# First trips taken out of the register loops on the Scalar and Vector engines: the edge scatter and the node-table phase

A Trainium2 kernel in raw Bass, reviewed for correctness before it was run.

## The reference

~~~python
import numpy as np
import jax
import jax.numpy as jnp
def _softmax(x, axis=-1):
    return jax.nn.softmax(x, axis=axis)
def _gelu(x):
    return jax.nn.gelu(x, approximate=True)
def _silu(x):
    return jax.nn.silu(x)
def _sigmoid(x):
    return jax.nn.sigmoid(x)
def _layernorm(x, axis=-1, eps=1e-05):
    m = jnp.mean(x, axis=axis, keepdims=True)
    v = jnp.var(x, axis=axis, keepdims=True)
    return (x - m) / jnp.sqrt(v + eps)
def _scatter_add(tgt, idx, src, axis=0):
    return tgt.at[idx].add(src)
def _segment_sum(src, seg, n):
    return jax.ops.segment_sum(src, seg, n)
kernel_name = 'mk_gnn_preln_d1_gnn_r8_954763'
def setup_inputs(seed: int=0):
    np.random.seed(seed)
    _w = jnp.asarray
    def _rec_inputs():
        import jax
        import jax.numpy as jnp
        _gk = jax.random.key(seed)
        x = -0.000202 + 1 * jax.random.normal(jax.random.fold_in(_gk, 1), (12500, 128), jnp.float32)
        src = jax.random.randint(jax.random.fold_in(_gk, 2), (400000,), 0, 12500, jnp.int32)
        dst = jax.random.randint(jax.random.fold_in(_gk, 3), (400000,), 0, 12500, jnp.int32)
        _o = jnp.argsort(dst, stable=True)
        src = src[_o]
        dst = dst[_o]
        return (x, src, dst)
    x, src, dst = _rec_inputs()
    def _L0_gnn_setup():
        import jax, jax.numpy as jnp
        import numpy as np
        N_NODES = 6250
        N_EDGES = 100000
        DIM = 128
        BN_EPS = 1e-05
        key = jax.random.key(seed)
        ks = jax.random.split(key, 12)
        d = DIM
        s = 1.0 / np.sqrt(d)
        x = jax.random.normal(ks[0], (N_NODES, d), dtype=jnp.float32)
        edge_index = jax.random.randint(ks[1], (2, N_EDGES), 0, N_NODES, dtype=jnp.int64)
        W_msg = jax.random.uniform(ks[2], (d, d), jnp.float32, -s, s)
        b_msg = jax.random.uniform(ks[3], (d,), jnp.float32, -s, s)
        sa = 1.0 / np.sqrt(2 * d)
        W_att = jax.random.uniform(ks[4], (2 * d, 1), jnp.float32, -sa, sa)
        b_att = jax.random.uniform(ks[5], (1,), jnp.float32, -sa, sa)
        W_ih = jax.random.uniform(ks[6], (3 * d, d), jnp.float32, -s, s)
        b_ih = jax.random.uniform(ks[7], (3 * d,), jnp.float32, -s, s)
        W_hh = jax.random.uniform(ks[8], (3 * d, d), jnp.float32, -s, s)
        b_hh = jax.random.uniform(ks[9], (3 * d,), jnp.float32, -s, s)
        gamma = jnp.ones((d,), jnp.float32)
        beta = jnp.zeros((d,), jnp.float32)
        return {'x': x, 'edge_index': edge_index, 'W_msg': W_msg, 'b_msg': b_msg, 'W_att': W_att, 'b_att': b_att, 'W_ih': W_ih, 'b_ih': b_ih, 'W_hh': W_hh, 'b_hh': b_hh, 'gamma': gamma, 'beta': beta}
    _L0_gnn_all = _L0_gnn_setup()
    _L0_gnn_in = {k: v for k, v in _L0_gnn_all.items() if k in ('W_msg', 'b_msg', 'W_att', 'b_att', 'W_ih', 'b_ih', 'W_hh', 'b_hh', 'gamma', 'beta')}
    del _L0_gnn_all
    return {'x': x, 'src': src, 'dst': dst, 'L0_gnn_W_msg': _L0_gnn_in['W_msg'], 'L0_gnn_b_msg': _L0_gnn_in['b_msg'], 'L0_gnn_W_att': _L0_gnn_in['W_att'], 'L0_gnn_b_att': _L0_gnn_in['b_att'], 'L0_gnn_W_ih': _L0_gnn_in['W_ih'], 'L0_gnn_b_ih': _L0_gnn_in['b_ih'], 'L0_gnn_W_hh': _L0_gnn_in['W_hh'], 'L0_gnn_b_hh': _L0_gnn_in['b_hh'], 'L0_gnn_gamma': _L0_gnn_in['gamma'], 'L0_gnn_beta': _L0_gnn_in['beta']}
def reference(x, src, dst, L0_gnn_W_msg, L0_gnn_b_msg, L0_gnn_W_att, L0_gnn_b_att, L0_gnn_W_ih, L0_gnn_b_ih, L0_gnn_W_hh, L0_gnn_b_hh, L0_gnn_gamma, L0_gnn_beta):
    import jax
    import jax.numpy as jnp
    def _L0_gnn_ref(x, edge_index, W_msg, b_msg, W_att, b_att, W_ih, b_ih, W_hh, b_hh, gamma, beta):
        import jax, jax.numpy as jnp
        import numpy as np
        N_NODES = 6250
        N_EDGES = 100000
        DIM = 128
        BN_EPS = 1e-05
        num_nodes, d = x.shape
        src = edge_index[0]
        dst = edge_index[1]
        xs = x[src]
        xd = x[dst]
        att = jax.nn.sigmoid(xs @ W_att[:d] + xd @ W_att[d:] + b_att)
        messages = (xs @ W_msg + b_msg) * att
        aggregated = jax.ops.segment_sum(messages, dst, num_segments=num_nodes)
        gi = aggregated @ W_ih.T + b_ih
        gh = x @ W_hh.T + b_hh
        i_r, i_z, i_n = jnp.split(gi, 3, axis=1)
        h_r, h_z, h_n = jnp.split(gh, 3, axis=1)
        r = jax.nn.sigmoid(i_r + h_r)
        z = jax.nn.sigmoid(i_z + h_z)
        n = jnp.tanh(i_n + r * h_n)
        h_new = (1.0 - z) * n + z * x
        mean = jnp.mean(h_new, axis=0)
        var = jnp.var(h_new, axis=0)
        return gamma * (h_new - mean) * jax.lax.rsqrt(var + BN_EPS) + beta
    edge_index = jnp.stack([src, dst])
    h = jnp.maximum(_layernorm(x, axis=-1), 0.0)
    x = x + _L0_gnn_ref(h, edge_index, L0_gnn_W_msg, L0_gnn_b_msg, L0_gnn_W_att, L0_gnn_b_att, L0_gnn_W_ih, L0_gnn_b_ih, L0_gnn_W_hh, L0_gnn_b_hh, L0_gnn_gamma, L0_gnn_beta)
    return x
_drawn_inputs = setup_inputs
def setup_inputs(seed=0):
    import zlib
    import numpy as np
    out = dict(_drawn_inputs(seed))
    spreads = {'L0_gnn_gamma': (1.0, 0.2), 'L0_gnn_beta': (0.0, 0.1)}
    factors = {'L0_gnn_b_ih': 4.688, 'L0_gnn_b_hh': 4.889}
    for name, (base, spread) in spreads.items():
        noise = np.random.default_rng([zlib.crc32(name.encode()), seed]).standard_normal(out[name].shape)
        drawn = base * np.exp(spread * noise) if base else spread * noise
        out[name] = jnp.asarray(drawn.astype(out[name].dtype))
    for name, factor in factors.items():
        out[name] = (out[name] * factor).astype(out[name].dtype)
    return out
~~~

## The kernel before

This version passed the check below.

Parts that the change does not touch are left out, as marked.

~~~python
from contextlib import ExitStack
import concourse.bass as bass
from concourse import mybir
F32 = mybir.dt.float32
I32 = mybir.dt.int32
U32 = mybir.dt.uint32
ALU = mybir.AluOpType
ACT = mybir.ActivationFunctionType
AX_X = mybir.AxisListType.X
ENGINE = mybir.EngineType
P = 128
SLOTS = 16
RING = 4
LAG = 2
CHUNK = 512
TPC = CHUNK // P
PER_TURN = 4
EPS = 1e-5
BOUNDED = "node ids and counts of blocks: 0 to the number of nodes by their definition"
def up(n, m):
    return -(-n // m) * m
def tiles_of(width):
    return [(j, min(P, width - j * P)) for j in range(-(-width // P))]
def earlier(turn, j, k):
    return (j - k, turn + 1) if j >= k else (j - k + SLOTS, turn)
def uses(turn, b, ring):
    return turn * (PER_TURN // ring) + b // ring
def back(turn, b, k):
    return (turn, b - k) if b >= k else (turn - 1, b - k + PER_TURN)
def wait_reuse(engine, semaphore, times):
    if not (isinstance(times, int) and times == 0):
        engine.wait_ge(semaphore, times)
def gnn_program(nc, x, src, dst, W_msg, b_msg, W_att, b_att, W_ih, b_ih, W_hh, b_hh, gamma, beta, out):
    NODES, D = x.shape
    EDGES = src.shape[0]
    assert D == P and EDGES % P == 0
    TILES = EDGES // P
    ROWS = next(r for r in range(P, 0, -1) if TILES % r == 0)
    COLS = TILES // ROWS
    STEPS = up(TILES, SLOTS)
    TURNS = STEPS // SLOTS
    EXTRA = up((NODES - 1) // P, SLOTS)
    EXTRA_TURNS = EXTRA // SLOTS
    assert EXTRA <= P and 0 < TILES % SLOTS
    ROW = D + 1
    REC = SLOTS + 4
    READY = SLOTS
    PAD = NODES + P
    CHUNKS = -(-NODES // CHUNK)
    LAST = NODES - (CHUNKS - 1) * CHUNK
    FULL_TURNS = (CHUNKS - 1) // PER_TURN
    assert (CHUNKS - 1) % PER_TURN == 0 and FULL_TURNS > 1
    assert COLS == CHUNKS
    BLOCKS = -(-NODES // P)
    X_PARTS = CHUNKS // 5
    LAST_BLOCK = NODES - (BLOCKS - 1) * P
    table = nc.dram_tensor("node_table", (NODES, ROW), F32, kind="Internal").ap()
    hT_dram = nc.dram_tensor("hT_spill", (P, NODES), F32, kind="Internal").ap()
    ex_starts_dram = nc.dram_tensor("extra_starts", (EXTRA, 1), I32, kind="Internal").ap()
    def width_of(c):
        return LAST if isinstance(c, int) and c == CHUNKS - 1 else CHUNK
    with ExitStack() as ctx:
        def sb(name, shape, dt=F32):
            return ctx.enter_context(nc.sbuf_tensor(name, shape, dt))
        def sem(name):
            return ctx.enter_context(nc.semaphore(name))
        def sems(name, n):
            return [sem(f"{name}{i}") for i in range(n)]
        ident = sb("ident", [P, P])
        ones = sb("ones", [P, P])
        before = sb("before", [P, P])
        lane = sb("lane", [P, P])
        lane_p = sb("lane_p", [P, 1])
        eps = sb("eps", [P, 1])
        w_table = sb("w_table", [P, ROW])
        w_att_dst = sb("w_att_dst", [P, 1])
        w_att_dst_wide = sb("w_att_dst_wide", [P, P])
        b_table = sb("b_table", [P, ROW])
        b_att_all = sb("b_att_all", [P, 1])
        gates_nat = sb("gates_nat", [P, 6, P])
        gates = sb("gates", [P, 6, P])
        b_gates = sb("b_gates", [P, 6])
        b_rz = sb("b_rz", [P, 2])
        gamma_c = sb("gamma_c", [P, 1])
        beta_c = sb("beta_c", [P, 1])
        src_cols = sb("src_cols", [P, STEPS + EXTRA + SLOTS])
        dst_cols = sb("dst_cols", [P, STEPS + EXTRA])
        records = sb("records", [1, TURNS + EXTRA_TURNS, REC], I32)
        agg = sb("agg", [P, PAD])
        region = sb("region", [P, max(PAD, CHUNKS * CHUNK)])
        dst_score = region[:, 0:PAD]
        x_again = region[:, 0:CHUNKS * CHUNK].rearrange("p (t d) -> p t d", d=D)
        first_i = sb("first_i", [ROWS, COLS], I32)
        last_i = sb("last_i", [ROWS, COLS], I32)
        more_i = sb("more_i", [ROWS, COLS], I32)
# ... lines 96 to 130 left out
        ps = ctx.enter_context(nc.psum_tensor("ps", [P, 8, 512], F32))
# ... lines 132 to 135 left out
        R_SUM, Z_SUM, I_N, H_N = (slice(g * P, (g + 1) * P) for g in range(4))
# ... lines 137 to 174 left out
        gates_ready = sem("gates_ready")
        steps_added = sem("steps_added")
        prefix_made = sem("prefix_made")
        prefix_summed = sem("prefix_summed")
# ... lines 179 to 206 left out
        o_stored = sems("o_stored", 4)
        def record(turn, engine):
            _, values = nc.values_load_multi_w_load_instructions(
                records[0:1, bass.ds(turn, 1), 0:SLOTS + 1].rearrange("o t r -> o (t r)"), engines=[engine],
# ... lines 211 to 221 left out
        def _(sp):
# ... lines 223 to 245 left out
            def store_rows(turn, b):
# ... lines 247 to 251 left out
                else:
                    for j, n in tiles_of(LAST):
                        sp.dma_start(table[c * CHUNK + j * P:c * CHUNK + j * P + n, :],
                                     rows_out[0:n, b % 2, j, :]).then_inc(table_stored[b % 2], 16)
            def iteration(turn, b):
                c = PER_TURN * turn + b
                known = isinstance(turn, int)
# ... lines 259 to 277 left out
            for b in range(PER_TURN):
                iteration(0, b)
            by_row = dst.rearrange("(p c e) -> p c e", c=COLS, e=P)
            whole = TILES // SLOTS
# ... lines 282 to 284 left out
            with nc.allow_non_contiguous_dma(reason="one destination per tile of edges"):
# ... lines 286 to 289 left out
                sp.dma_start(records[0:1, whole, 0:TILES - whole * SLOTS], rest[:, :, 0]).then_inc(records_loaded, 16)
            with sp.Fori(1, FULL_TURNS - 1) as turn:
                for b in range(PER_TURN):
                    iteration(turn, b)
            sp.dma_start(gates_nat[:, 0:3, :], W_ih.rearrange("(g o) d -> o g d", o=P)).then_inc(gru_consts, 16)
            sp.dma_start(gates_nat[:, 3:6, :], W_hh.rearrange("(g o) d -> o g d", o=P)).then_inc(gru_consts, 16)
# ... lines 296 to 302 left out
            for c in range(CHUNKS - 1 - PER_TURN, CHUNKS + 3):
                iteration(c // PER_TURN, c % PER_TURN)
            sp.wait_ge(more_totalled, 2)
            with any_extra(sp, ENGINE.SP):
                sp.wait_ge(ex_made, 1)
                sp.dma_start(ex_starts_dram, ex_start[0:EXTRA, :]).then_inc(ex_stored, 16)
                sp.wait_ge(ex_stored, 16)
                sp.dma_start(records[0:1, TURNS:TURNS + EXTRA_TURNS, 0:SLOTS],
                             ex_starts_dram.rearrange("(o t j) k -> o t (j k)", o=1, j=SLOTS)).then_inc(ex_records, 16)
            sp.wait_ge(h_stored[0], 16 * (CHUNKS // 2 + 1))
            sp.wait_ge(h_stored[1], 16 * (CHUNKS // 2))
            with sp.Fori(0, BLOCKS - 1) as c:
                sp.wait_ge(block_free, c + 1)
                sp.dma_start(h_blk[:, :], hT_dram[:, bass.ds(c * P, P)]).then_inc(h_loaded, 16)
            sp.wait_ge(block_free, BLOCKS)
            sp.dma_start(h_blk[:, 0:LAST_BLOCK], hT_dram[:, NODES - LAST_BLOCK:NODES]).then_inc(h_loaded, 16)
            def store_out(turn, b):
# ... lines 320 to 324 left out
                else:
                    for j, n in tiles_of(LAST):
                        sp.dma_start(out[c * CHUNK + j * P:c * CHUNK + j * P + n, :], xbuf[0:n, b, j, :]
                                     ).then_inc(o_stored[b], 16)
            with sp.Fori(0, FULL_TURNS) as turn:
                for b in range(PER_TURN):
                    store_out(turn, b)
            store_out(FULL_TURNS, 0)
            sp.wait_ge(o_stored[0], 16 * (FULL_TURNS + len(tiles_of(LAST))))
            for b in range(1, PER_TURN):
                sp.wait_ge(o_stored[b], 16 * FULL_TURNS)
        @block.gpsimd
        def _(pool):
# ... lines 338 to 350 left out
            nc.gpsimd.memset(dst_cols[:, TILES:], -1.0).then_inc(consts_made, 1)
            nc.gpsimd.memset(records[:, TURNS - 1:, :], NODES).then_inc(consts_made, 1)
            def iteration(turn, b):
                c = PER_TURN * turn + b
                known = isinstance(turn, int)
# ... lines 356 to 370 left out
            for b in range(PER_TURN):
                iteration(0, b)
            with pool.Fori(1, FULL_TURNS) as turn:
                for b in range(PER_TURN):
                    iteration(turn, b)
            for b in range(2):
                iteration(FULL_TURNS, b)
            last_stores = 16 * (CHUNKS // 2 + len(tiles_of(LAST)))
            def gather(j):
# ... lines 380 to 390 left out
            for j in range(SLOTS):
                pool.wait_ge(idx_first, 1)
                gather(j)
            with pool.Fori(1, TURNS) as turn:
                steps(turn)
            pool.wait_ge(more_totalled, 2)
            with any_extra(pool, ENGINE.Pool):
                pool.wait_ge(ex_idx_made, 1)
                for i, edges in enumerate((src, dst)):
# ... lines 400 to 402 left out
                pool.wait_ge(ex_idx_first, 1)
                with pool.Fori(TURNS, TURNS + EXTRA_TURNS) as turn:
                    steps(turn)
        @block.scalar
        def _(act):
            def iteration(turn, b):
                c = PER_TURN * turn + b
                known = isinstance(turn, int)
# ... lines 411 to 437 left out
                    if width_of(c) == CHUNK:
                        nc.scalar.mul(agg[:, bass.ds(c * CHUNK, CHUNK)].rearrange("p (t d) -> p t d", d=P),
                                      ones[:, :].unsqueeze(1).broadcast_to((P, TPC, P)), 0.0).then_inc(agg_zeroed, 1)
                    else:
                        for a in range(c * CHUNK, PAD, P):
                            last = nc.scalar.mul(agg[:, a:min(a + P, PAD)], ones[:, 0:min(P, PAD - a)], 0.0)
                        last.then_inc(agg_zeroed, 1)
            act.wait_ge(consts_made, 10)
            act.wait_ge(table_consts, 16 * 5)
            for b in range(PER_TURN):
                iteration(0, b)
            with act.Fori(1, FULL_TURNS) as turn:
                for b in range(PER_TURN):
                    iteration(turn, b)
            for b in range(PER_TURN):
                iteration(FULL_TURNS, b)
            nc.scalar.mul(dst_score[:, NODES:PAD], ones[:, 0:PAD - NODES], 0.0).then_inc(score_done, 1)
            act.wait_ge(edges_kept, COLS)
            nc.scalar.copy(idx_ring[:, :], src_cols[:, 0:SLOTS]).then_inc(idx_first, 1)
            act.wait_ge(records_made, 1)
            act.wait_ge(score_done, CHUNKS + 1)
            def gate(turn, j, start):
                act.wait_ge(gathered[j], 16 * (turn + 1))
                if j % RING == RING - 1:
                    first = j + 1 - RING
                    nc.scalar.copy(idx_ring[:, first:j + 1], src_cols[:, bass.ds((turn + 1) * SLOTS + first, RING)]
                                   ).then_inc(idx_ready[j // RING], 1)
                k, times = earlier(turn, j, RING)
                wait_reuse(act, mask_ready[k], times)
                nc.scalar.activation(gate_ring[:, j % RING, :], dst_score[:, bass.ds(start, P)], ACT.Sigmoid,
                                     bias=row_ring[:, j, D:ROW]).then_inc(gates_ready, 1)
            def gru_rz(c, w):
                act.wait_ge(gru_summed, c + 1)
                nc.scalar.activation(r_blk[:, 0:w], ps[:, 7, R_SUM][:, 0:w], ACT.Sigmoid, bias=b_rz[:, 0:1]
                                     ).then_inc(r_done, 1)
                nc.scalar.activation(z_blk[:, 0:w], ps[:, 7, Z_SUM][:, 0:w], ACT.Sigmoid, bias=b_rz[:, 1:2]
                                     ).then_inc(z_gate_done, 1)
            def gru_n(c, w):
                act.wait_ge(u_done, c + 1)
                nc.scalar.activation(n_blk[:, 0:w], t_blk[:, 0:w], ACT.Tanh, bias=b_gates[:, 2:3]).then_inc(n_done, 1)
            blocks_through = act.alloc_register("act_blocks_through")
            act.reg_mov(blocks_through, 0)
            act.wait_ge(gates_kept, 3)
            with act.Fori(0, TURNS) as turn:
                starts = record(turn, ENGINE.Activation)
                for j in range(SLOTS):
                    gate(turn, j, starts[j])
                    if j == SLOTS // 2 - 2:
                        with act.If_lt(blocks_through, starts[READY]):
                            gru_rz(act.snap(blocks_through, min_val=0, max_val=BLOCKS - 2), P)
                    if j == SLOTS // 2 + 2:
                        with act.If_lt(blocks_through, starts[READY]):
                            gru_n(act.snap(blocks_through, min_val=0, max_val=BLOCKS - 2), P)
                            act.reg_add(blocks_through, blocks_through, 1)
            with any_extra(act, ENGINE.Activation):
                act.wait_ge(ex_kept, 1)
                nc.scalar.copy(idx_ring[:, :], src_cols[:, STEPS:STEPS + SLOTS]).then_inc(ex_idx_first, 1)
                act.wait_ge(ex_records, 16)
                with act.Fori(TURNS, TURNS + EXTRA_TURNS) as turn:
                    starts = record(turn, ENGINE.Activation)
                    for j in range(SLOTS):
                        gate(turn, j, starts[j])
            act.wait_ge(agg_complete, 1)
            for k in range(X_PARTS):
                a = k * 5 * CHUNK
                if a + 5 * CHUNK <= NODES:
                    act.dma_start(x_again[:, k * 5 * TPC:(k + 1) * 5 * TPC, :],
                                  x[a:a + 5 * CHUNK, :].rearrange("(t p) d -> p t d", p=P)).then_inc(x_back, 16)
                else:
                    whole = NODES // P
                    act.dma_start(x_again[:, k * 5 * TPC:whole, :],
                                  x[a:whole * P, :].rearrange("(t p) d -> p t d", p=P)).then_inc(x_back, 16)
                    act.dma_start(x_again[0:NODES - whole * P, whole, :], x[whole * P:NODES, :]
                                  ).then_inc(x_back, 16)
            with act.Fori(act.snap(blocks_through, min_val=0, max_val=BLOCKS - 2), BLOCKS - 1) as c:
                gru_rz(c, P)
                gru_n(c, P)
            gru_rz(BLOCKS - 1, LAST_BLOCK)
            gru_n(BLOCKS - 1, LAST_BLOCK)
            act.wait_ge(bn_line, 1)
            nc.scalar.activation(bn[:, 0:1], bn_mv[:, 1:2], ACT.Sqrt, bias=eps[:, 0:1]).then_inc(bn_std, 1)
            act.wait_ge(bn_line, 5)
            def scale_step(turn, b):
                c, r = PER_TURN * turn + b, b % 2
                w = width_of(c)
                wait_reuse(act, y_turned[r], uses(turn, b, 2))
                nc.scalar.activation(hbuf[:, r, 0:w], agg[:, bass.ds(c * CHUNK, w)], ACT.Identity,
                                     bias=bn[:, 3:4], scale=bn[:, 2:3]).then_inc(y_done[r], 1)
            for b in range(PER_TURN):
                scale_step(0, b)
            with act.Fori(1, FULL_TURNS) as turn:
                for b in range(PER_TURN):
                    scale_step(turn, b)
            scale_step(FULL_TURNS, 0)
        @block.vector
        def _(dve):
            line = [0]
            def link(ins):
                line[0] += 1
                ins.then_inc(dve_line, 1)
                dve.wait_ge(dve_line, line[0])
            def iteration(turn, b):
                c = PER_TURN * turn + b
                known = isinstance(turn, int)
# ... lines 542 to 548 left out
                        t2, b2 = back(turn, b, 2)
                        dve.wait_ge(z_first_done[b2], t2 + 1)
                    dve.wait_ge(stats_done[r], uses(turn, b, 2) + 1)
                    dve.sem_inc(waits_passed, 1)
                    for j, n in tiles:
                        last = nc.vector.bn_aggr(mv[0:n, r, j, :], stats[0:n, r, j, :])
                    last.then_inc(mv_done[r], 1)
                if not known or 0 <= c - 1 < CHUNKS:
                    t1, b1 = back(turn, b, 1)
                    r1, tiles = b1 % 2, tiles_of(width_of(c - 1))
                    dve.wait_ge(std_done[r1], uses(t1, b1, 2) + 1)
                    nc.vector.reciprocal(rstd[:, r1, 0:len(tiles)], std[:, r1, 0:len(tiles)]
                                         ).then_inc(rstd_done[r1], 1)
                    dve.wait_ge(rstd_done[r1], uses(t1, b1, 2) + 1)
                    wait_reuse(dve, z_turned[r1], uses(t1, b1, 2))
                    dve.sem_inc(waits_passed, 1)
                    for j, n in tiles[1:]:
                        last = nc.vector.tensor_scalar(zbuf[0:n, r1, j, :], xbuf[0:n, b1, j, :],
                                                       mv[0:n, r1, j, 0:1], rstd[0:n, r1, j:j + 1],
                                                       ALU.subtract, ALU.mult)
                    last.then_inc(z_rest_done[b1], 1)
                if not known or 0 <= c - 3 < CHUNKS:
                    t3, b3 = back(turn, b, 3)
                    d, r = c - 3, b3 % 2
                    dve.wait_ge(rows_summed[r], uses(t3, b3, 2) + 1)
                    if not known or d >= 2:
                        dve.wait_ge(table_stored[r], 16 * uses(t3, b3, 2))
                    if width_of(d) == CHUNK:
                        for half in range(2):
                            last = nc.vector.tensor_tensor(
                                rows_out[:, r, 2 * half:2 * half + 2, :],
                                ps[:, 2 + 2 * r + half, :].rearrange("p (t d) -> p t d", t=2)[:, :, 0:ROW],
                                b_table[:, :].unsqueeze(1).broadcast_to((P, 2, ROW)), ALU.add)
                    else:
                        for j, n in tiles_of(LAST):
                            last = nc.vector.tensor_tensor(rows_out[0:n, r, j, :], ps_rows(r, j)[0:n, :],
                                                           b_table[0:n, :], ALU.add)
                    last.then_inc(rows_done[r], 1)
            iteration(0, 0)
            dve.wait_ge(consts_made, 10)
            dve.wait_ge(table_consts, 16 * 5)
            nc.vector.tensor_scalar(w_att_dst_wide[:, :], ones[:, :], w_att_dst[:, 0:1], None, ALU.mult
                                    ).then_inc(wide_made, 1)
            for b in range(1, PER_TURN):
                iteration(0, b)
            with dve.Fori(1, FULL_TURNS) as turn:
                for b in range(PER_TURN):
                    iteration(turn, b)
            for b in range(PER_TURN):
                iteration(FULL_TURNS, b)
            dve.wait_ge(firsts_loaded, 32)
            link(nc.vector.tensor_tensor(more_i[:, :], last_i[:, :], first_i[:, :], ALU.subtract))
            link(nc.vector.tensor_scalar(more_i[:, :], more_i[:, :], P.bit_length() - 1, None, ALU.arith_shift_right))
            link(nc.vector.tensor_copy(more_f[:, :], more_i[:, :]))
            nc.vector.tensor_reduce(more_row[:, :], more_f[:, :], AX_X, ALU.add).then_inc(more_counted, 1)
            dve.wait_ge(more_totalled, 1)
            nc.vector.tensor_copy(more_all[0:1, :], ps[0:1, 7, 0:1])
            link(nc.vector.tensor_scalar(none_more[0:1, :], ps[0:1, 7, 0:1], 0.5, None, ALU.is_lt))
            dve.wait_ge(records_loaded, 16 * (SLOTS + 1))
            ready = records[0:1, 0:TURNS, READY]
            link(nc.vector.tensor_scalar(ready, records[0:1, 0:TURNS, 0], P.bit_length() - 1, None,
                                         ALU.arith_shift_right))
            nc.vector.tensor_scalar(ready, ready, float(BLOCKS - 2), none_more[0:1, 0:1], ALU.min, ALU.mult
                                    ).then_inc(records_made, 1)
            nc.vector.tensor_copy(row_before[0:1, :], none_more[0:1, :]).then_inc(more_totalled, 1)
            dve.wait_ge(gru_consts, 16 * 10)
            nc.vector.tensor_tensor(b_rz[:, :], b_gates[:, 0:2], b_gates[:, 3:5], ALU.add).then_inc(gates_kept, 1)
            for g in range(2):
                dve.wait_ge(gates_turned, g + 1)
                nc.vector.tensor_copy(gates[:, 3 * g:3 * g + 3, :],
                                      ps[:, 5 + g, 0:3 * P].rearrange("p (g d) -> p g d", d=P)).then_inc(gates_kept, 1)
            nc.vector.memset(bn[:, 0:4], 0.0).then_inc(block_free, 1)
            def mask(turn, j):
                dve.wait_ge(gates_ready, turn * SLOTS + (j + 1))
                k, times = earlier(turn, j, RING)
                wait_reuse(dve, summed[k], times)
                nc.vector.scalar_tensor_tensor(
                    out=mask_ring[:, j % RING, :], in0=lane[:, :], scalar=dst_cols[:, bass.ds(turn * SLOTS + j, 1)],
                    in1=gate_ring[:, j % RING, :], op0=ALU.is_equal, op1=ALU.mult).then_inc(mask_ready[j], 1)
            def add(turn, j, start):
                dve.wait_ge(summed[j], turn + 1)
                dve.wait_ge(steps_added, turn * SLOTS + j)
                window = agg[:, bass.ds(start, P)]
                nc.vector.tensor_tensor(window, ps_slot(j), window, ALU.add).then_inc(steps_added, 1)
            def gru_tu(c, w):
                dve.wait_ge(r_done, c + 1)
                dve.wait_ge(z_gate_done, c + 1)
                nc.vector.scalar_tensor_tensor(out=t_blk[:, 0:w], in0=ps[:, 7, H_N][:, 0:w], scalar=b_gates[:, 5:6],
                                               in1=r_blk[:, 0:w], op0=ALU.add, op1=ALU.mult).then_inc(t_done, 1)
                dve.wait_ge(t_done, c + 1)
                nc.vector.tensor_tensor(t_blk[:, 0:w], ps[:, 7, I_N][:, 0:w], t_blk[:, 0:w], ALU.add
                                        ).then_inc(u_done, 1)
            def gru_new(c, w):
                dve.wait_ge(n_done, c + 1)
                dve.wait_ge(h_loaded, 16 * (c + 1))
                new = agg[:, bass.ds(c * P, w)]
                nc.vector.tensor_tensor(t_blk[:, 0:w], h_blk[:, 0:w], n_blk[:, 0:w], ALU.subtract).then_inc(d_done, 1)
                dve.wait_ge(d_done, c + 1)
                nc.vector.tensor_tensor(t_blk[:, 0:w], z_blk[:, 0:w], t_blk[:, 0:w], ALU.mult).then_inc(e_done, 1)
                dve.wait_ge(e_done, c + 1)
                nc.vector.tensor_tensor(new, n_blk[:, 0:w], t_blk[:, 0:w], ALU.add).then_inc(new_done, 1)
                dve.wait_ge(new_done, c + 1)
                nc.vector.bn_stats(bn_all[:, bass.ds(c, 1), :].rearrange("p o s -> p (o s)"), new
                                   ).then_inc(block_free, 1)
            blocks_through = dve.alloc_register("dve_blocks_through")
            dve.reg_mov(blocks_through, 0)
            dve.wait_ge(agg_zeroed, CHUNKS)
            dve.wait_ge(edges_kept, COLS)
            dve.wait_ge(records_made, 1)
            with dve.Fori(0, TURNS) as turn:
                starts = record(turn, ENGINE.DVE)
                for j in range(SLOTS):
                    mask(turn, j)
                    if j >= LAG:
                        add(turn, j - LAG, starts[j - LAG])
                    if j == SLOTS // 2:
                        with dve.If_lt(blocks_through, starts[READY]):
                            gru_tu(dve.snap(blocks_through, min_val=0, max_val=BLOCKS - 2), P)
                    if j == SLOTS // 2 + 4:
                        with dve.If_lt(blocks_through, starts[READY]):
                            gru_new(dve.snap(blocks_through, min_val=0, max_val=BLOCKS - 2), P)
                            dve.reg_add(blocks_through, blocks_through, 1)
                for j in range(SLOTS - LAG, SLOTS):
                    add(turn, j, starts[j])
            with any_extra(dve, ENGINE.DVE):
                nc.vector.tensor_tensor_scan(more_sum[:, :], ones[0:ROWS, 0:COLS], more_f[:, :], 0.0, ALU.mult, ALU.add
                                             ).then_inc(prefix_made, 1)
                dve.wait_ge(prefix_summed, 1)
                link(nc.vector.tensor_copy(row_before[:, :], ps[0:ROWS, 7, 0:1]))
                link(nc.vector.tensor_scalar(more_sum[:, :], more_sum[:, :], row_before[:, 0:1], None, ALU.add))
                link(nc.vector.memset(count[:, :, :], 0.0))
                for c in range(COLS):
                    link(nc.vector.tensor_scalar(at_or_below[:, :], lane[0:ROWS, 0:EXTRA], more_sum[:, c:c + 1], None,
                                                 ALU.is_ge))
                    nc.vector.tensor_tensor(count[:, 0, :], count[:, 0, :], at_or_below[:, :], ALU.add)
                    link(nc.vector.scalar_tensor_tensor(
                        out=count[:, 1, :], in0=at_or_below[:, :], scalar=more_f[:, c:c + 1], in1=count[:, 1, :],
                        op0=ALU.mult, op1=ALU.add))
                nc.vector.tensor_copy(row_before[:, :], count[:, 0, 0:1]).then_inc(ex_counted, 1)
                dve.wait_ge(ex_counts_summed, 1)
                tile_k, done_k = ps[0:EXTRA, 7, 8:9], ps[0:EXTRA, 7, 16:17]
                e = ex[0:EXTRA, :]
                nc.vector.tensor_scalar(ex_idx[0:EXTRA, :], tile_k, float(TILES - 1), None, ALU.min
                                        ).then_inc(ex_idx_made, 1)
                nc.vector.tensor_scalar(e[:, 0:1], tile_k, float(TILES), None, ALU.is_ge)
                link(nc.vector.tensor_tensor(e[:, 1:2], lane_p[0:EXTRA, :], done_k, ALU.subtract))
                link(nc.vector.tensor_scalar(e[:, 1:2], e[:, 1:2], 1.0, float(P), ALU.add, ALU.mult))
                dve.wait_ge(ex_gathered, 32)
                link(nc.vector.tensor_copy(ex_f[0:EXTRA, :, :], ex_int[0:EXTRA, :, :]))
                link(nc.vector.tensor_tensor(e[:, 2:3], e[:, 1:2], ex_f[0:EXTRA, 1, 0:1], ALU.add))
                link(nc.vector.tensor_scalar(e[:, 3:4], e[:, 2:3], -1.0, float(NODES), ALU.mult, ALU.add))
                link(nc.vector.tensor_tensor(e[:, 4:5], e[:, 3:4], e[:, 0:1], ALU.mult))
                link(nc.vector.tensor_tensor(e[:, 5:6], e[:, 4:5], e[:, 2:3], ALU.add))
                link(nc.vector.tensor_copy(ex_start[0:EXTRA, :], e[:, 5:6]))
                nc.vector.tensor_scalar(ex_f[0:EXTRA, 1, :], ex_f[0:EXTRA, 1, :], e[:, 5:6], None, ALU.subtract
# ... lines 704 to 708 left out
                dve.wait_ge(ex_kept, 1)
                with dve.Fori(TURNS, TURNS + EXTRA_TURNS) as turn:
                    starts = record(turn, ENGINE.DVE)
                    for j in range(SLOTS):
                        mask(turn, j)
                        add(turn, j, starts[j])
            nc.vector.memset(bn[:, 0:4], 0.0).then_inc(agg_complete, 1)
            with dve.Fori(dve.snap(blocks_through, min_val=0, max_val=BLOCKS - 2), BLOCKS - 1) as c:
                gru_tu(c, P)
                gru_new(c, P)
# ... lines 719 to 730 left out
            def out_step(turn, b):
# ... lines 732 to 734 left out
                if width_of(c) == CHUNK:
                    last = nc.vector.tensor_tensor(xbuf[:, b, :, :], ps[:, r, :].rearrange("p (t d) -> p t d", d=D),
                                                   x_again[:, bass.ds(c * TPC, TPC), :], ALU.add)
                else:
                    for j, n in tiles_of(LAST):
                        last = nc.vector.tensor_tensor(xbuf[0:n, b, j, :], ps[0:n, r, j * P:(j + 1) * P],
                                                       x_again[0:n, c * TPC + j, :], ALU.add)
                last.then_inc(o_done[b], 1)
            dve.wait_ge(x_back, 16 * (X_PARTS + 1))
            for b in range(PER_TURN):
                out_step(0, b)
            with dve.Fori(1, FULL_TURNS) as turn:
                for b in range(PER_TURN):
                    out_step(turn, b)
            out_step(FULL_TURNS, 0)
        @block.tensor
        def _(pe):
            def iteration(turn, b):
                c = PER_TURN * turn + b
                known = isinstance(turn, int)
# ... lines 755 to 783 left out
            pe.wait_ge(consts_made, 10)
            iteration(0, 0)
            pe.wait_ge(wide_made, 1)
            for b in range(1, PER_TURN):
                iteration(0, b)
            with pe.Fori(1, FULL_TURNS) as turn:
                for b in range(PER_TURN):
                    iteration(turn, b)
            for b in range(3):
                iteration(FULL_TURNS, b)
            pe.wait_ge(edges_kept, COLS)
            pe.wait_ge(score_done, CHUNKS)
# ... lines 796 to 808 left out
            def scatter(turn, j):
                pe.wait_ge(mask_ready[j], turn + 1)
                if j >= RING:
                    pe.wait_ge(steps_added, turn * SLOTS + (j + 1 - RING))
                elif not isinstance(turn, int):
                    pe.wait_ge(steps_added, turn * SLOTS - (RING - 1 - j))
                nc.tensor.matmul(ps_slot(j), row_ring[:, j, 0:D], mask_ring[:, j % RING, :],
                                 start=True, stop=True).then_inc(summed[j], 1)
# ... lines 817 to 828 left out
            for j in range(SLOTS):
                scatter(0, j)
            with pe.Fori(1, TURNS) as turn:
                _, (complete,) = nc.values_load_multi_w_load_instructions(
                    records[0:1, bass.ds(turn, 1), READY:READY + 1].rearrange("o t r -> o (t r)"),
                    engines=[ENGINE.PE], min_val=0, max_val=NODES, skip_runtime_bounds_check_because=BOUNDED)
                for j in range(SLOTS):
                    scatter(turn, j)
                    if j == 1:
                        with pe.If_lt(blocks_through, complete):
                            pe.wait_ge(steps_added, turn * SLOTS)
                            gru(pe.snap(blocks_through, min_val=0, max_val=BLOCKS - 2), P)
                            pe.reg_add(blocks_through, blocks_through, 1)
            with any_extra(pe, ENGINE.PE):
                pe.wait_ge(prefix_made, 1)
                nc.tensor.matmul(ps[0:ROWS, 7, 0:1], before[0:ROWS, 0:ROWS], more_sum[:, COLS - 1:COLS],
# ... lines 845 to 853 left out
                last.then_inc(ex_turned, 1)
                with pe.Fori(TURNS, TURNS + EXTRA_TURNS) as turn:
                    for j in range(SLOTS):
                        scatter(turn, j)
            pe.wait_ge(agg_complete, 1)
            with pe.Fori(pe.snap(blocks_through, min_val=0, max_val=BLOCKS - 2), BLOCKS - 1) as c:
                gru(c, P)
            gru(BLOCKS - 1, LAST_BLOCK)
# ... lines 862 to 870 left out
            for b in range(PER_TURN):
                back_step(0, b)
            with pe.Fori(1, FULL_TURNS) as turn:
                for b in range(PER_TURN):
                    back_step(turn, b)
            back_step(FULL_TURNS, 0)
_INS = ['x', 'src', 'dst', 'L0_gnn_W_msg', 'L0_gnn_b_msg', 'L0_gnn_W_att', 'L0_gnn_b_att', 'L0_gnn_W_ih',
        'L0_gnn_b_ih', 'L0_gnn_W_hh', 'L0_gnn_b_hh', 'L0_gnn_gamma', 'L0_gnn_beta']
def kernel(**inputs):
    import numpy as _np
    import concourse.bacc as _bacc
    from concourse import mybir as _mybir
    from concourse.bass_utils import run_bass_kernel_spmd as _run
    nc = _bacc.Bacc("TRN2", target_bir_lowering=False, num_devices=1)
    arrays, args = {}, []
    for name in _INS:
        a = _np.ascontiguousarray(inputs[name])
        arrays[f"in_{name}_dram"] = a
        args.append(nc.dram_tensor(f"in_{name}_dram", a.shape, _mybir.dt.from_np(a.dtype), kind="ExternalInput").ap())
    shape = inputs['x'].shape
    args.append(nc.dram_tensor("out_0_dram", shape, _mybir.dt.float32, kind="ExternalOutput").ap())
# ... lines 892 to 895 left out
~~~

## The change

The first trip of the edge loop on the Scalar and Vector engines, and the second trip of the Vector engine's node-table loop, are written out with Python integers instead of running inside `Fori`. With a known turn, the helpers leave out waits whose bound is zero, such as `wait_ge(steps_added, 0)` and `wait_ge(table_stored[r], 0)`. The peeled edge turn also drops the `If_lt` tests for finished blocks. The loops then start one turn later, and the assertion on `FULL_TURNS` is raised to match.

~~~diff
--- before.py
+++ after.py
@@ -48,9 +48,9 @@
     PAD = NODES + P
     CHUNKS = -(-NODES // CHUNK)
     LAST = NODES - (CHUNKS - 1) * CHUNK
     FULL_TURNS = (CHUNKS - 1) // PER_TURN
-    assert (CHUNKS - 1) % PER_TURN == 0 and FULL_TURNS > 1
+    assert (CHUNKS - 1) % PER_TURN == 0 and FULL_TURNS > 2
     assert COLS == CHUNKS
     BLOCKS = -(-NODES // P)
     X_PARTS = CHUNKS // 5
     LAST_BLOCK = NODES - (BLOCKS - 1) * P
@@ -477,9 +477,12 @@
                 nc.scalar.activation(n_blk[:, 0:w], t_blk[:, 0:w], ACT.Tanh, bias=b_gates[:, 2:3]).then_inc(n_done, 1)
             blocks_through = act.alloc_register("act_blocks_through")
             act.reg_mov(blocks_through, 0)
             act.wait_ge(gates_kept, 3)
-            with act.Fori(0, TURNS) as turn:
+            starts = record(0, ENGINE.Activation)
+            for j in range(SLOTS):
+                gate(0, j, starts[j])
+            with act.Fori(1, TURNS) as turn:
                 starts = record(turn, ENGINE.Activation)
                 for j in range(SLOTS):
                     gate(turn, j, starts[j])
                     if j == SLOTS // 2 - 2:
@@ -588,11 +591,11 @@
             dve.wait_ge(consts_made, 10)
             dve.wait_ge(table_consts, 16 * 5)
             nc.vector.tensor_scalar(w_att_dst_wide[:, :], ones[:, :], w_att_dst[:, 0:1], None, ALU.mult
                                     ).then_inc(wide_made, 1)
-            for b in range(1, PER_TURN):
-                iteration(0, b)
-            with dve.Fori(1, FULL_TURNS) as turn:
+            for c in range(1, 2 * PER_TURN):
+                iteration(c // PER_TURN, c % PER_TURN)
+            with dve.Fori(2, FULL_TURNS) as turn:
                 for b in range(PER_TURN):
                     iteration(turn, b)
             for b in range(PER_TURN):
                 iteration(FULL_TURNS, b)
@@ -626,9 +629,9 @@
                     out=mask_ring[:, j % RING, :], in0=lane[:, :], scalar=dst_cols[:, bass.ds(turn * SLOTS + j, 1)],
                     in1=gate_ring[:, j % RING, :], op0=ALU.is_equal, op1=ALU.mult).then_inc(mask_ready[j], 1)
             def add(turn, j, start):
                 dve.wait_ge(summed[j], turn + 1)
-                dve.wait_ge(steps_added, turn * SLOTS + j)
+                wait_reuse(dve, steps_added, turn * SLOTS + j)
                 window = agg[:, bass.ds(start, P)]
                 nc.vector.tensor_tensor(window, ps_slot(j), window, ALU.add).then_inc(steps_added, 1)
             def gru_tu(c, w):
                 dve.wait_ge(r_done, c + 1)
@@ -654,9 +657,13 @@
             dve.reg_mov(blocks_through, 0)
             dve.wait_ge(agg_zeroed, CHUNKS)
             dve.wait_ge(edges_kept, COLS)
             dve.wait_ge(records_made, 1)
-            with dve.Fori(0, TURNS) as turn:
+            starts = record(0, ENGINE.DVE)
+            for j in range(SLOTS):
+                mask(0, j)
+                add(0, j, starts[j])
+            with dve.Fori(1, TURNS) as turn:
                 starts = record(turn, ENGINE.DVE)
                 for j in range(SLOTS):
                     mask(turn, j)
                     if j >= LAG:
~~~

## The check

The check is the build for the chip, then a run in the instruction-level simulator with its race detector on. The run must end, and the outputs must be finite and agree with the reference within bounds. The ways it can end:

A. it passes
B. a data race: two accesses to the same memory (SBUF, PSUM or DRAM) that nothing orders, a PSUM bank conflict among them
C. a semaphore race: a wait that different increments can meet, or an increment or clear that is not ordered with a wait and can change what the wait sees
D. deadlock or hang: instructions wait on each other for ever, whether the build finds the cycle, the simulator stops, or the run times out
E. NaN or inf turns up in an output or on the way
F. wrong values: finite, but they differ from the reference by more than the check allows
G. a read of memory that was never written or still holds another tile's data, or an access out of bounds
H. the build refuses the kernel: no space, an operand or instruction that the hardware rules do not allow, or a check of the builder such as low-precision accumulation
I. the chip stops the program with an error

## The review, before the run

Sizes: NODES 12500, TILES 3125, ROWS 125, COLS = CHUNKS = 25, TURNS 196, FULL_TURNS 6, BLOCKS 98. The new assertion `FULL_TURNS > 2` holds, and `dve.Fori(2, FULL_TURNS)` runs four trips.

**Vector, node table.**
- `for c in range(1, 2 * PER_TURN)` covers c = 1..7, the loop covers 8..23 and the tail 24..27. No chunk is missed or doubled.
- For c = 4..7 the visible guards on c-1 and c-3 are all true. Each trip still gives two `waits_passed` increments and the same counts on `mv_done`, `rstd_done`, `z_rest_done` and `rows_done`.
- `width_of` gives 512 for these ints.
- The one wait lost is at c = 4, d = 1, where `d >= 2` is false. Its bound was 16*uses(0,1,2) = 0, and d = 1 is the first use of `rows_out[:, 1]`.
- At c = 5, d = 2 the bound is 16, as before.

**Scalar, turn 0.**
- `earlier(0, j, RING)` gives times 0 for j < 4, which is skipped and is the first use of `gate_ring`. For j >= 4 it gives `mask_ready[j-4] >= 1`.
- The `idx_ring` refill at j = 3, 7, 11, 15 still follows the four `gathered` waits of its group.
- `gates_ready` reaches 16. In turn 1, j = 0, the wait is `mask_ready[12] >= 1`, which is correct.

**Vector, turn 0.** This is the place that deserves the least trust, because `mask(0, j)` is now followed at once by `add(0, j)`, without LAG.
- `add(0, j)` waits for `summed[j] >= 1`. PE's `scatter(0, j)` needs `mask_ready[j] >= 1`, just issued, and for j >= 4 `steps_added >= j-3`, which `add(0, j-4)` has met. There is no cycle.
- From the Vector engine, ACT's `gate(0, j+4)` needs only `mask_ready[j]`, so `add(0, j)` does not hold it back. The extra-window loop already uses this mask-then-add order.
- `add(0, 0)` drops a wait at zero. For j >= 1 the wait `steps_added >= j` still orders overlapping `agg` windows.
- After the peel `steps_added` is 16. In turn 1 `add(turn, 0)` waits for 16, PE's `scatter(1, 0)` for 13, and PE's `gru` for 16. All are met before DVE's first blocking step of that turn.
- PSUM slot reuse is still held by `steps_added`, and `mask_ring` reuse by `summed`.

**Blocks in flight.** At turn 0 READY is (first destination >> 7) * none_more. The sorted destinations start near node 0, so it is 0 and `If_lt(0, 0)` never fired. PE already skipped turn 0. The three `blocks_through` registers therefore stay in step, and each is set to 0 before the peel.

**Memory and operands.**
- `record(0, …)` comes after `wait_ge(records_made, 1)` on both engines. That follows DVE's wait on `records_loaded`, so row 0 is written and ordered.
- The later record DMA touches rows from TURNS upward only.
- `bass.ds` with an integer start is already used by `out_step(0, b)` and `gru_new(BLOCKS - 1, …)`.
- `agg` and `dst_score` windows stay inside PAD = 12628.

**Registers.** The peel adds one more set of 17 loaded values per engine. It is dead before the loop loads its own set, and the `any_extra` branch is already a second such site. The loop body's peak does not grow.

**Semaphores.** Each of `steps_added`, `summed[j]`, `mask_ready[j]` and `gates_ready` has one incrementing engine, in program order. No total changes.

**Numerics.** The additions keep the same order, so the values match the previous version.

The remaining doubt is in code not shown: the guard before the `z_first_done` wait with an integer turn of 1, and register pressure at build.

A 0.93, B 0.015, C 0.015, D 0.01, E 0.003, F 0.007, G 0.005, H 0.014, I 0.001

Forecast: A

## The result

The version passed the check.

## Which parts matter

Each of these was run through the same check:

- the change without its part at lines 52 to 52 (from `assert (CHUNKS - 1) % PER_TURN == 0 and FULL_TURNS > 1`) of the kernel before: passed the check
- the change without its part at lines 481 to 481 (from `with act.Fori(0, TURNS) as turn:`) of the kernel before: passed the check
- the change without its part at lines 630 to 630 (from `dve.wait_ge(steps_added, turn * SLOTS + j)`) of the kernel before: passed the check

## Why

**The new order on the Vector engine.** The loop body runs `add` two slots behind `mask` (`LAG = 2`). The peeled turn runs `mask(0, j)` and then `add(0, j, starts[j])`.

`add(0, j)` stops at `dve.wait_ge(summed[j], turn + 1)`, so `scatter(0, j)` must be able to finish. That matmul waits for `mask_ready[j] >= 1`, which the `mask` just before it posts. For j >= 4 it also waits for `steps_added >= j - 3`, which `add(0, j - 4)`, earlier in Vector order, brings about. For j below 4 the `elif not isinstance(turn, int)` branch leaves that wait out at turn 0. On the Scalar engine `gate(0, j)` for j >= 4 needs `mask_ready[j - 4] >= 1`, which an earlier Vector instruction posts. No wait points forward.

**Counts carried into the loop.** The peel makes 16 additions, so `steps_added` reaches 16 with no help from turn 1. There `add(turn, 0)` asks for 16, `scatter` at j = 0 asks for 13, and a `gru` would ask for 16. The Scalar peel brings `gates_ready` to 16, and `mask` at j = 0 of turn 1 asks for 17. Copying the lagged loop body without its closing `range(SLOTS - LAG, SLOTS)` additions would have left `steps_added` at 14. The wait for 16 would then never be met.

**The dropped wait.** `wait_reuse` skips only an integer zero, so among the additions only `add(0, 0)` loses its wait. `gate(0, j)` and `mask(0, j)` for j below 4 lose reuse waits whose bound was likewise zero. For j >= 1 the wait on `steps_added` still separates one read-modify-write of an `agg` window from the next. The clearing of `agg` is ordered before the peel by `dve.wait_ge(agg_zeroed, CHUNKS)`. With the old `dve.wait_ge` line kept, the check also passed, so this part is not needed for correctness.

**The missing block tests.** All three engines must agree on how many blocks have gone through. The printed PE loop already started at turn 1, with its test inside, and turn 0 on PE was plain `scatter`.

The run that left out the Scalar part at line 481 is informative. There the Scalar engine still tests `If_lt(blocks_through, starts[READY])` at turn 0. Had it entered, `gru_rz` would have waited for `gru_summed >= 1`. PE can post that only after `scatter` at j = 1 of turn 1, which needs a mask and hence a gate of turn 1 from the same stopped Scalar engine. That run passed, so `READY` was 0 at turn 0 with these inputs. A first destination of 128 or more together with no extra windows would have closed that circle in the kernel before. With the peel on both engines, all three test first at turn 1. Such an input was not run.

**Reading row 0 of the records.** `record(0, …)` stands after `wait_ge(records_made, 1)` on both engines. Placed above that wait, it would have read `records` unordered with the Vector writes of the `READY` column.

**The node table.** `for c in range(1, 2 * PER_TURN)` covers 1 to 7, `Fori(2, FULL_TURNS)` covers 8 to 23, and the tail covers 24 to 27. Leaving the loop start at 1 would have run the steps c = 4 to 7 twice. At c = 4 the store wait is skipped because d is 1, and its bound was 0. At c = 5 it is 16, as in the loop.

**The assertion.** `FULL_TURNS` is 6, so both bounds hold, and leaving this part out passed as expected.

**Not settled.** The runs do not separate the node-table peel or the Vector edge peel from the rest, because no run leaves either out. The mapping behind `ps_slot` and lines 542 to 548 are not printed, so PSUM reuse and the guards there rest on the passing run. Whether the change saves time is not shown.

## On a chip

No chip run is shown. The Trainium skill's page on VectorE reports that a same-engine read after a write without a semaphore can return stale data on silicon. The code keeps a `steps_added` wait between successive `agg` additions and the waits dropped in the printed code were for zero, so nothing printed suggests that the change adds such a hazard.

## The review in hindsight

The forecast was right. The deciding step was the count through the peeled turn: `scatter(0, j)` needs only the `mask` just issued and `add(0, j-4)`, and `steps_added` enters turn 1 at 16.

One step rested on the inputs and not on a line: "The sorted destinations start near node 0, so it is 0 and `If_lt(0, 0)` never fired." That the test did not fire holds for this draw, as the run without the Scalar part confirms; that run does not show whether a low first destination or `none_more` made `READY` 0. The review noted that "PE already skipped turn 0" but did not follow it through: a nonzero `READY` at turn 0 would have hung the kernel before, and the peel takes that case away.

The phrase "All are met before DVE's first blocking step of that turn" is also loose. The last increment arrives on completion, which may come while the Vector engine is already waiting. What holds is that no later Vector instruction is needed for it.

## What to carry to other kernels

When a first trip is peeled out of a loop, carry the semaphore totals across the seam: the count that the peel leaves, plus what the loop itself adds first, must meet the loop's waits on every engine that uses it. If the peel reorders work inside the trip, check each wait against increments earlier in that new order. When the peel drops a conditional, check that every engine keeping the same counter makes its first test at the same trip. A wait whose bound is zero gives no order, so dropping it loses none; before dropping any other wait, name what else orders the two accesses.
